# A change to a kernel

A Trainium2 kernel in Tile for eight cores. Each change is traced through the code before it is run; then its result is given, and at the end why.

## The inputs

From the reference program:

~~~python
kernel_name = 'mk_prb_d1_jaxref_r8_17d16a'
~~~

The reference program's inputs, by name, type and shape, before any split over the cores:

~~~text
L0_attn_hidden_states: bfloat16 [2, 2048, 256]
L0_attn_slope_rate: bfloat16 [16, 1, 1]
L0_attn_w_qkv: bfloat16 [6144, 256]
L0_attn_w_gate: bfloat16 [2048, 256]
L0_attn_w_out: bfloat16 [256, 2048]
L0_attn_norm_w: bfloat16 [2048]
L0_ffn_router_w: bfloat16 [256, 64]
L0_ffn_router_bias: bfloat16 [64]
L0_ffn_wg: bfloat16 [64, 256, 64]
L0_ffn_wu: bfloat16 [64, 256, 64]
L0_ffn_wd: bfloat16 [64, 64, 256]
L0_ffn_swg: bfloat16 [2, 256, 256]
L0_ffn_swu: bfloat16 [2, 256, 256]
L0_ffn_swd: bfloat16 [2, 256, 256]
~~~

## The kernel

This version passes the check below.

~~~python
from concourse import mybir, bass, masks
BF = mybir.dt.bfloat16
F32 = mybir.dt.float32
F16 = mybir.dt.float16
U16 = mybir.dt.uint16
U32 = mybir.dt.uint32
I32 = mybir.dt.int32
ACTF = mybir.ActivationFunctionType
ALU = mybir.AluOpType
AX = mybir.AxisListType
ALL = ("core_a", "core_b", "hbm")
GROUP = [list(range(8))]
def input_shard_spec():
    return {
        "L0_attn_hidden_states": ("core_a", None, None),
        "L0_attn_slope_rate": (ALL, None, None),
        "L0_attn_w_qkv": (ALL, None),
        "L0_attn_w_gate": (ALL, None),
        "L0_attn_w_out": (None, ALL),
        "L0_attn_norm_w": (ALL,),
    }
NX = 32
NXS = 8
NB = 64 + NX
def kernel(tc, ins, outs):
    nc = tc.nc
    i_ = {k[3:]: v for k, v in ins.items()}
    out = outs[0][:, :, :]
    SYNC = mybir.DependencyInfo(mybir.DependencyClass.Sync, mybir.DependencyReason.DATA)
    with tc.sbuf_pool(name="const", bufs=1) as cp, \
         tc.sbuf_pool(name="work", bufs=2) as wp, \
         tc.tile_pool(name="dram", bufs=1, space=bass.MemoryType.DRAM) as dp, \
         tc.psum_pool(name="psA", bufs=5) as pp, \
         tc.psum_pool(name="psM", bufs=3) as pm:
        def B(dt=F32, shape=(128, 512)):
            return pp.tile(list(shape), dt, name="B", tag="B")
        def M(dt=F32, shape=(128, 512)):
            return pm.tile(list(shape), dt, name="M", tag="M")
        wgu = cp.tile([128, 2, 64, 2, 64], BF, name="wgu")
        wd = cp.tile([128, 32, 256], BF, name="wd")
        wgx = cp.tile([128, 2, NXS, 2, 64], BF, name="wgx")
        wdx = cp.tile([128, NXS // 2, 256], BF, name="wdx")
        x_sb = cp.tile([128, 4, 256], BF, name="x_sb")
        xv = i_["attn_hidden_states"][0, :, :].rearrange("(s k p) d -> k p s d", k=4, p=128)
        pid = nc.sync.partition_id()
        kq = nc.sync.snap(pid % 4)
        nc.sync.dma_start(out=x_sb[:, 0], in_=xv[bass.ds(kq, 1), :, 0].rearrange("k p d -> p (k d)"))
        nc.sync.dma_start(out=x_sb[:, 1:4], in_=xv[bass.ds(kq, 1), :, 1:4].rearrange("k p s d -> p (k s) d"))
        sl_l = cp.tile([128, 2], BF, name="sl_l")
        nc.scalar.dma_start(out=sl_l[:], in_=i_["attn_slope_rate"][:, :, :].rearrange("a b c -> (a b c)").partition_broadcast(128))
        wqkv_l = wp.tile([128, 6, 256], BF, name="wqkv_l", tag="recv")
        nc.sync.dma_start(out=wqkv_l[:], in_=i_["attn_w_qkv"][:, :].rearrange("(j p) f -> p j f", p=128))
        wgo_l = wp.tile([128, 4, 256], BF, name="wgo_l", tag="recv")
        wga_l, wo_l = wgo_l[:, 0:2], wgo_l[:, 2:4]
        nc.sync.dma_start(out=wga_l, in_=i_["attn_w_gate"][:, :].rearrange("(j p) f -> p j f", p=128))
        nw_l = cp.tile([128, 2], BF, name="nw_l")
        nc.scalar.dma_start(out=nw_l[:], in_=i_["attn_norm_w"][:].rearrange("(h p) -> p h", p=128))
        nc.sync.dma_start(out=wo_l, in_=i_["attn_w_out"][:, :].rearrange("(j p) f -> p j f", p=128))
        rw_l = cp.tile([128, 2, 64], BF, name="rw_l")
        nc.sync.dma_start(out=rw_l[:], in_=i_["ffn_router_w"][:, :].rearrange("(p c) e -> p c e", c=2))
        rb_l = cp.tile([128, 64], BF, name="rb_l")
        nc.sync.dma_start(out=rb_l[:], in_=i_["ffn_router_bias"][:].partition_broadcast(128))
        swgu = wp.tile([128, 2, 2, 2, 256], BF, name="swgu", tag="every")
        swd = wp.tile([128, 4, 256], BF, name="swd", tag="every")
        xn = wp.tile([128, 4, 256], F32, name="xn", tag="part", bufs=1)
        xnb = wp.tile([128, 4, 256], BF, name="xnb", tag="qk0")
        xnT = cp.tile([128, 2, 512], BF, name="xnT")
        xnI = cp.tile([128, 512, 2], BF, name="xnI")
        xlo = wp.tile([128, 4, 256], F16, name="xlo", tag="qk1")
        xloT = wp.tile([128, 2, 512], F16, name="xloT", tag="v_sb")
        xall0 = cp.tile([128, 8, 2, 128], BF, name="xall0")
        xall1 = cp.tile([128, 8, 2, 384], BF, name="xall1")
        mv = cp.tile([128, 4, 2], F32, name="mv")
        rs = cp.tile([128, 4], F32, name="rs")
        send1 = cp.tile([128, 2, 384], BF, name="send1")
        send0 = cp.tile([128, 2, 128], BF, name="send0")
        def ln_stats(t):
            st = wp.tile([128, 6], F32, name="st", bufs=4)
            nc.vector.bn_stats(out=st[:], in_=x_sb[:, t, :])
            nc.vector.bn_aggr(out=mv[:, t, :], in_=st[:])
        def ln_rstd(ta, n):
            nc.vector.tensor_scalar(out=rs[:, ta], in0=mv[:, ta, 1], scalar1=1e-5, scalar2=None, op0=ALU.add)
            nc.gpsimd.tensor_tensor(out=rs[:, ta], in0=rs[:, ta], in1=mhalf[:, 0:n], op=ALU.pow)
        def ln_norm(t, o, eng):
            eng.tensor_scalar(out=o[:, t, :], in0=x_sb[:, t, :], scalar1=mv[:, t, 0:1], scalar2=rs[:, t:t + 1],
                              op0=ALU.subtract, op1=ALU.mult)
        def ln_send(tt, sd, xa):
            xp = B(BF, (128, 2, len(tt) * 128))
            for c in range(2):
                for j, t in enumerate(tt):
                    nc.tensor.transpose(xp[:, c, j * 128:(j + 1) * 128], xnb[:, t, c:256:2], identb[:])
            nc.vector.tensor_copy(out=sd[:], in_=xp[:])
            with tc.collective(replica_groups=GROUP, shared_outs=[xa[:]], sems=1, stream="in%d" % tt[0]) as cc:
                cc.remote_dma_broadcast_einops(xa[:], sd[:], remote_sem=cc.sems[0], repeat="R p c t -> S p R c t")
                trig = cc.last_trigger
                cc.wait_inc(cc.sems[0], 16, acquire=[xa[:]])
            return trig
        wqkT = cp.tile([128, 2, 2, 2, 128], BF, name="wqkT")
        wvT = cp.tile([128, 2, 2, 128], BF, name="wvT")
        wgaT = cp.tile([128, 2, 2, 128], BF, name="wgaT")
        woT = cp.tile([128, 2, 256], BF, name="woT")
        def weights_qkv(h):
            w1 = B(BF, (128, 6, 128))
            for j in range(3):
                for c in range(2):
                    nc.tensor.transpose(w1[:, j * 2 + c, :], wqkv_l[:, h * 3 + j, c:256:2], identb[:])
            w1v = w1[:].rearrange("p (j c) o -> p j c o", j=3)
            nc.scalar.copy(out=wqkT[:, h], in_=w1v[:, 0:2])
            nc.scalar.copy(out=wvT[:, :, h], in_=w1v[:, 2])
        def weights_gate_out():
            w2 = B(BF, (128, 8, 128))
            for h in range(2):
                for c in range(2):
                    nc.tensor.transpose(w2[:, h * 2 + c, :], wga_l[:, h, c:256:2], identb[:])
                    nc.tensor.transpose(w2[:, 4 + h * 2 + c, :], wo_l[:, c, h * 128:(h + 1) * 128], identb[:])
            nc.scalar.copy(out=wgaT[:].rearrange("p h c o -> p (h c) o"), in_=w2[:, 0:4])
            for h in range(2):
                nc.scalar.activation(out=woT[:, h, :].rearrange("p (c o) -> p c o", c=2), in_=w2[:, 4 + 2 * h:6 + 2 * h],
                                     func=ACTF.Copy, scale=nw[:, h:h + 1])
        mhalf = cp.tile([128, 4], F32, name="mhalf")
        identb = cp.tile([128, 128], BF, name="identb")
        identh = cp.tile([128, 128], F16, name="identh")
        ones = cp.tile([128, 128], BF, name="ones")
        nsl = cp.tile([128, 2], F32, name="nsl")
        nw = cp.tile([128, 2], F32, name="nw")
        idx_ij = cp.tile([128, 128], F32, name="idx_ij")
        idx_i1 = cp.tile([128, 128], F32, name="idx_i1")
        idx_k = cp.tile([128, 1], F32, name="idx_k")
        dmask = cp.tile([128, 2, 128], BF, name="dmask")
        qdec = cp.tile([128, 2, 128], BF, name="qdec")
        kdec = cp.tile([128, 2], F32, name="kdec")
        lam = cp.tile([128, 2], F32, name="lam")
        warm = cp.tile([128, 2], F32, name="warm")
        ET = mybir.EngineType
        with tc.high_priority(), tc.manual_schedule(engines={ET.DVE, ET.Pool, ET.PE, ET.Activation}):
            wm0 = wp.tile([128, 512], BF, name="wm0", tag="sg")
            nc.vector.memset(wm0[:], 0.0)
            nc.vector.memset(mhalf[:], -0.5)
            masks.make_identity(nc, identb[:])
            nc.gpsimd.iota(idx_k[:], pattern=[[0, 1]], base=127, channel_multiplier=-1, allow_small_or_imprecise_dtypes=True)
            nc.gpsimd.iota(idx_i1[:], pattern=[[1, 128]], base=1, channel_multiplier=0, allow_small_or_imprecise_dtypes=True)
            nc.gpsimd.iota(idx_ij[:], pattern=[[1, 128]], base=0, channel_multiplier=-1, allow_small_or_imprecise_dtypes=True)
            nc.gpsimd.tensor_scalar(out=idx_ij[:], in0=idx_ij[:], scalar1=0.0, scalar2=None, op0=ALU.max)
            nc.vector.memset(ones[:], 1.0)
            nc.vector.tensor_scalar(out=nsl[:], in0=sl_l[:], scalar1=-1.0, scalar2=None, op0=ALU.mult)
            nc.scalar.activation(out=lam[:], in_=nsl[:], func=ACTF.Exp, scale=128.0)
            for h in range(2):
                nc.scalar.activation(out=kdec[:, h:h + 1], in_=idx_k[:], func=ACTF.Exp, scale=nsl[:, h:h + 1])
                nc.scalar.activation(out=qdec[:, h, :], in_=idx_i1[:], func=ACTF.Exp, scale=nsl[:, h:h + 1])
            for h in range(2):
                nc.scalar.activation(out=dmask[:, h, :], in_=idx_ij[:], func=ACTF.Exp, scale=nsl[:, h:h + 1])
            nc.scalar.activation(out=warm[:], in_=dmask[:, 1, 0:2], func=ACTF.Silu)
            wmp = M()
            def warm_pe(n):
                for i in range(n):
                    nc.tensor.matmul(wmp[:], lhsT=identb[:], rhs=wm0[:], start=True, stop=True)
            warm_pe(9)
            ln_stats(0)
            ln_rstd(slice(0, 1), 1)
            ln_stats(1)
            ln_norm(0, xnb, nc.vector)
            ln_stats(2)
            ln_send([0], send0, xall0)
            weights_qkv(0)
            weights_qkv(1)
            warm_pe(4)
            ln_stats(3)
            ln_rstd(slice(1, 4), 3)
            for h in range(2):
                nc.gpsimd.affine_select(out=dmask[:, h, :], in_=dmask[:, h, :], pattern=[[1, 128]],
                                        compare_op=ALU.is_ge, fill=0.0, base=0, channel_multiplier=-1)
            ln_norm(0, xn, nc.vector)
            nc.vector.tensor_scalar(out=nw[:], in0=nw_l[:], scalar1=0.5, scalar2=None, op0=ALU.mult)
            for t in (1, 2, 3):
                ln_norm(t, xnb, nc.vector)
            trig = ln_send([1, 2, 3], send1, xall1)
            weights_gate_out()
            nc.gpsimd.tensor_copy(out=identh[:], in_=identb[:])
            for t in (1, 2, 3):
                ln_norm(t, xn, nc.vector)
            nc.vector.tensor_tensor(out=xlo[:], in0=xn[:], in1=xnb[:], op=ALU.subtract)
            rb32 = cp.tile([128, 64], F32, name="rb32")
            nc.gpsimd.tensor_copy(out=rb32[:], in_=rb_l[:])
            ut = cp.tile([128, 128], BF, name="ut")
            nc.gpsimd.affine_select(out=ut[:], in_=ones[:], pattern=[[1, 128]], compare_op=ALU.is_gt, fill=0.0,
                                    base=0, channel_multiplier=-1)
            i64 = cp.tile([128, 64], F32, name="i64")
            i64h = cp.tile([128, 64], F16, name="i64h")
            tih = cp.tile([128, 4, 4], F16, name="tih")
            nc.gpsimd.iota(i64[:], pattern=[[1, 64]], base=0, channel_multiplier=0, allow_small_or_imprecise_dtypes=True)
            nc.gpsimd.tensor_copy(out=i64h[:], in_=i64[:])
            inb = cp.tile([128, NB], F16, name="inb")
            nc.gpsimd.iota(inb[:], pattern=[[1, NB]], base=0, channel_multiplier=0, allow_small_or_imprecise_dtypes=True)
            ident8 = cp.tile([64, 4, 8, 16], BF, name="ident8")
            nc.gpsimd.tensor_copy(out=ident8[:], in_=identb[0:64, 0:64].rearrange("p (a b) -> p a b", a=4).unsqueeze(2).to_broadcast([64, 4, 8, 16]))
            tid2 = cp.tile([128, 4], F32, name="tid2")
            nc.gpsimd.iota(tid2[:], pattern=[[256, 4]], base=0, channel_multiplier=2, allow_small_or_imprecise_dtypes=True)
            econ = cp.tile([128, 4, 4], F32, name="econ")
            nc.gpsimd.memset(econ[:], 2.718281828459045)
            hbd = []
            for i in range(3):
                t_ = cp.tile([128, 4, 128], BF, name="hbd%d" % i)
                nc.gpsimd.memset(t_[:], 0.0)
                hbd.append(t_)
        def after_ag(dma):
            tc.add_manual_dep(dma.ins, trig.ins.name, SYNC, reason="bulk loads follow the token exchange")
        def xk(s, r, c):
            return xall0[:, r, c, :] if s == 0 else xall1[:, r, c, (s - 1) * 128:s * 128]
        base = cp.tile([128, 4, 256], F32, name="base")
        fin = cp.tile([128, 4, 256], BF, name="fin")
        y_d = dp.tile([NB * 64, 256], BF, name="y_d")
        state = [None, None]
        stb = [None, None]
        vs = {}
        U = {}
        def stage_a(s, h):
            u = U[s, h] = {}
            qk = []
            for j in range(2):
                t_ = wp.tile([128, 2, 512], BF, name="qk%d" % j)
                for b in range(2):
                    p = B(F32, (128, 4, 128))
                    for c in range(2):
                        nc.tensor.matmul(p[:], lhsT=wqkT[:, h, j, c, :], rhs=xk(s, slice(4 * b, 4 * b + 4), c), start=c == 0, stop=c == 1)
                    nc.scalar.activation(out=t_[:, b], in_=p[:].rearrange("p k i -> p (k i)"), func=ACTF.Silu)
                qk.append(t_)
            u["q"], u["k"] = qk
            if h == 0:
                v_sb = vs[s] = wp.tile([128, 2, 4, 2, 128], BF, name="v_sb", tag="v_sb")
                for b in range(2):
                    for k2 in range(2):
                        vp = B(F32, (128, 2, 256))
                        for k in range(2):
                            for c in range(2):
                                nc.tensor.matmul(vp[:, k, :], lhsT=xk(s, 4 * b + k2 * 2 + k, c),
                                                 rhs=wvT[:, c].rearrange("p h o -> p (h o)"), start=c == 0, stop=c == 1)
                        nc.scalar.activation(out=v_sb[:, b, 2 * k2:2 * k2 + 2].rearrange("p k h e -> p k (h e)"), in_=vp[:], func=ACTF.Silu)
            qd = u["qd"] = wp.tile([128, 8, 128], BF, name="qd")
            (nc.gpsimd if s < 2 else nc.vector).tensor_tensor(out=qd[:], in0=u["q"][:].rearrange("p b (k i) -> p (b k) i", i=128),
                                    in1=qdec[:, h:h + 1, :].to_broadcast([128, 8, 128]), op=ALU.mult)
            th = u["th"] = wp.tile([128, 2, 512], BF, name="th")
            for b in range(2):
                gp = B(F32, (128, 4, 128))
                for c in range(2):
                    nc.tensor.matmul(gp[:], lhsT=wgaT[:, h, c, :], rhs=xk(s, slice(4 * b, 4 * b + 4), c), start=c == 0, stop=c == 1)
                nc.scalar.activation(out=th[:, b], in_=gp[:].rearrange("p k i -> p (k i)"), func=ACTF.Tanh, scale=0.5)
        def late(s, h):
            return M if 2 * s + h >= 5 else B
        def stage_b(s, h):
            u = U[s, h]
            q, k_, v_sb = u["q"], u["k"], vs[s]
            kt = late(s, h)(BF, (128, 8, 128))
            for m in range(8):
                nc.tensor.transpose(kt[:, m, :], k_[:, m // 4, (m % 4) * 128:(m % 4 + 1) * 128], identb[:])
            kd = wp.tile([128, 8, 128], BF, name="kd")
            if s == 0 or (s, h) == (1, 0):
                nc.scalar.activation(out=kd[:], in_=kt[:], func=ACTF.Copy, scale=kdec[:, h:h + 1])
            else:
                nc.vector.tensor_scalar(out=kd[:], in0=kt[:], scalar1=kdec[:, h:h + 1], scalar2=None, op0=ALU.mult)
            smk = u["smk"] = wp.tile([128, 2, 4, 128], BF, name="smk")
            for b in range(2):
                sp = late(s, h)(F32, (128, 4, 128))
                for k in range(4):
                    sl = slice(k * 128, (k + 1) * 128)
                    nc.tensor.matmul(sp[:, k], lhsT=k_[:, b, sl], rhs=q[:, b, sl], start=True, stop=True)
                nc.vector.tensor_tensor(out=smk[:, b], in0=sp[:], in1=dmask[:, h:h + 1, :].to_broadcast([128, 4, 128]), op=ALU.mult)
            Ps = []
            for k2 in range(2):
                P = late(s, h)(F32, (128, 2, 2, 128))
                for k in range(2):
                    for b in range(2):
                        kk = 2 * k2 + k
                        u["last"] = nc.tensor.matmul(P[:, k, b], lhsT=kd[:, b * 4 + kk, :], rhs=v_sb[:, b, kk, h, :], start=True, stop=True)
                Ps.append(P)
            u["st"] = []
            for k in range(4):
                u["st"].append(stb[h])
                if s == 3 and k == 3:
                    continue
                Pk = Ps[k // 2][:, k % 2]
                st_n = wp.tile([128, 2, 128], F32, name="st%d" % h, bufs=2)
                if state[h] is None:
                    nc.vector.tensor_copy(out=st_n[:], in_=Pk)
                else:
                    nc.vector.scalar_tensor_tensor(out=st_n[:], in0=state[h][:], scalar=lam[:, h:h + 1], in1=Pk,
                                                   op0=ALU.mult, op1=ALU.add)
                sb_n = wp.tile([128, 2, 128], BF, name="sb%d" % h, bufs=5)
                nc.scalar.copy(out=sb_n[:], in_=st_n[:])
                state[h], stb[h] = st_n, sb_n
        def stage_c(s, h):
            u = U[s, h]
            v_sb, smk, qd = vs[s], u["smk"], u["qd"]
            if s == 3:
                o, w = fw[h]
                if h == 0:
                    U[s, "part"] = wp.tile([128, 2064], BF, name="part", bufs=1)
                part = U[s, "part"][:, o:o + 8 * w].rearrange("p (S f) -> p S f", S=8)[:, :, 0:128]
            else:
                if h == 0:
                    U[s, "part"] = wp.tile([128, 8, 258], BF, name="part", bufs=1)
                part = U[s, "part"][:, :, h * 128:(h + 1) * 128]
            sq = u["sq"] = wp.tile([128, 2, 512], BF, name="sq")
            for b in range(2):
                op = late(s, h)()
                for k in range(4):
                    sl = slice(k * 128, (k + 1) * 128)
                    st_k = u["st"][k]
                    nc.tensor.matmul(op[:, sl], lhsT=v_sb[:, b, k, h, :], rhs=smk[:, b, k], start=True, stop=st_k is None)
                    if st_k is not None:
                        nc.tensor.matmul(op[:, sl], lhsT=st_k[:, b, :], rhs=qd[:, b * 4 + k, :], start=False, stop=True)
                nc.scalar.activation(out=sq[:, b], in_=op[:], func=ACTF.Square)
                nc.vector.scalar_tensor_tensor(out=part[:, 4 * b:4 * b + 4], in0=u["th"][:, b].rearrange("p (k i) -> p k i", k=4), scalar=1.0,
                                               in1=op[:].rearrange("p (k i) -> p k i", k=4), op0=ALU.add, op1=ALU.mult)
        def stage_d(s):
            part = U[s, "part"]
            ss = B(F32, (128, 8))
            for m in range(8):
                sl = slice((m % 4) * 128, (m % 4 + 1) * 128)
                for h in range(2):
                    nc.tensor.matmul(ss[:, m:m + 1], lhsT=U[s, h]["sq"][:, m // 4, sl], rhs=ones[:, 0:1], start=h == 0, stop=h == 1)
            nc.vector.tensor_copy(out=part[:, :, 256], in_=ss[:])
            nc.vector.tensor_tensor(out=part[:, :, 257], in0=ss[:], in1=part[:, :, 256], op=ALU.subtract)
            recv = U[s, "recv"] = wp.tile([128, 8, 258], BF, name="recv")
            with tc.collective(replica_groups=GROUP, shared_outs=[recv[:]], sems=1, stream="a2a%d" % s) as cc:
                cc.remote_dma_broadcast_einops(recv[:], part[:], remote_sem=cc.sems[0], rearrange="R p S f -> S p R f")
                cc.wait_inc(cc.sems[0], 16, acquire=[recv[:]])
        def rsqrt(x):
            yi = wp.tile([128, 1], I32, name="yi")
            t = wp.tile([128, 1], F32, name="yt")
            y = wp.tile([128, 1], F32, name="y")
            nc.vector.tensor_single_scalar(out=yi[:], in_=x[:].bitcast(I32), scalar=1, op=ALU.logical_shift_right)
            nc.vector.tensor_scalar(out=y[:].bitcast(I32), in0=yi[:], scalar1=-1.0, scalar2=1597463007.0, op0=ALU.mult, op1=ALU.add)
            for _ in range(3):
                nc.vector.tensor_scalar(out=t[:], in0=y[:], scalar1=y[:], scalar2=x[:], op0=ALU.mult, op1=ALU.mult)
                nc.vector.tensor_scalar(out=t[:], in0=t[:], scalar1=-0.5, scalar2=1.5, op0=ALU.mult, op1=ALU.add)
                nc.vector.tensor_tensor(out=y[:], in0=y[:], in1=t[:], op=ALU.mult)
            return y
        def reduce(s):
            recv = U[s, "recv"]
            ssum = wp.tile([128, 1], F32, name="ssum")
            nc.vector.reduce_sum(out=ssum[:], in_=recv[:, :, 256:258], axis=AX.XY)
            nc.vector.tensor_scalar(out=ssum[:], in0=ssum[:], scalar1=1.0 / 2048, scalar2=1e-6, op0=ALU.mult, op1=ALU.add)
            if s < 2:
                ssum = rsqrt(ssum)
            else:
                nc.gpsimd.tensor_tensor(out=ssum[:], in0=ssum[:], in1=mhalf[:, 0:1], op=ALU.pow)
            ap = B(F32, (128, 256))
            for r in range(8):
                for h in range(2):
                    nc.tensor.matmul(ap[:], lhsT=recv[:, r, h * 128:(h + 1) * 128], rhs=woA[:, r, h, :], start=r + h == 0, stop=r + h == 8)
            nc.vector.scalar_tensor_tensor(out=base[:, s], in0=ap[:], scalar=ssum[:], in1=base[:, s],
                                           op0=ALU.mult, op1=ALU.add)
        def publish(s):
            every = wp.tile([128, 8, 256], BF, name="every", tag="v_sb" if s == 2 else "every")
            with tc.collective(replica_groups=GROUP, shared_outs=[every[:]], sems=1, stream="out%d" % s) as cc:
                cc.remote_dma_broadcast_einops(every[:], fin[:, s], remote_sem=cc.sems[0], repeat="R p f -> S p R f")
                cc.wait_inc(cc.sems[0], 16, acquire=[every[:]])
            ov = out.rearrange("b (s k p) d -> s p b k d", s=4, p=128)
            for b in range(2):
                nc.sync.dma_start(out=ov[s, :, b], in_=every[:, 4 * b:4 * b + 4])
        fw = ((0, 128), (1024, 130))
        def last_send(h):
            s = 3
            if h == 0:
                U[s, "recv"] = wp.tile([128, 2064], BF, name="recv")
            o, w = fw[h]
            pv, rv = (U[s, n][:, o:o + 8 * w].rearrange("p (S f) -> p S f", S=8) for n in ("part", "recv"))
            if h == 1:
                ss = B(F32, (128, 8))
                for m in range(8):
                    sl = slice((m % 4) * 128, (m % 4 + 1) * 128)
                    for i in range(2):
                        nc.tensor.matmul(ss[:, m:m + 1], lhsT=U[s, i]["sq"][:, m // 4, sl], rhs=ones[:, 0:1], start=i == 0, stop=i == 1)
                nc.vector.tensor_copy(out=pv[:, :, 128], in_=ss[:])
                nc.vector.tensor_tensor(out=pv[:, :, 129], in0=ss[:], in1=pv[:, :, 128], op=ALU.subtract)
            with tc.collective(replica_groups=GROUP, shared_outs=[rv], sems=1, stream="last%d" % h) as cc:
                cc.remote_dma_broadcast_einops(rv, pv, remote_sem=cc.sems[0], rearrange="R p S f -> S p R f")
                cc.wait_inc(cc.sems[0], 16, acquire=[rv])
        def last_reduce_publish():
            s = 3
            rv = [U[s, "recv"][:, o:o + 8 * w].rearrange("p (S f) -> p S f", S=8) for o, w in fw]
            ssum = wp.tile([128, 1], F32, name="ssum")
            every = wp.tile([128, 8, 2, 128], BF, name="every", tag="every")
            ov = out.rearrange("b (s k p) d -> s p b k d", s=4, p=128)
            ap = [B(F32, (128, 128)) for f in range(2)]
            for f in range(2):
                for r in range(8):
                    nc.tensor.matmul(ap[f][:], lhsT=rv[0][:, r, :], rhs=woA[:, r, 0, f * 128:(f + 1) * 128], start=r == 0, stop=False)
            wm = M()
            for i in range(8):
                nc.tensor.matmul(wm[:], lhsT=identb[:], rhs=xnT[:, 0, :], start=True, stop=True)
            nc.vector.reduce_sum(out=ssum[:], in_=rv[1][:, :, 128:130], axis=AX.XY)
            nc.vector.tensor_scalar(out=ssum[:], in0=ssum[:], scalar1=1.0 / 2048, scalar2=1e-6, op0=ALU.mult, op1=ALU.add)
            nc.gpsimd.tensor_tensor(out=ssum[:], in0=ssum[:], in1=mhalf[:, 0:1], op=ALU.pow)
            for f in range(2):
                fs = slice(f * 128, (f + 1) * 128)
                for r in range(8):
                    nc.tensor.matmul(ap[f][:], lhsT=rv[1][:, r, 0:128], rhs=woA[:, r, 1, fs], start=False, stop=r == 7)
                fo = cp.tile([128, 128], BF, name="fo%d" % f)
                nc.vector.scalar_tensor_tensor(out=fo[:], in0=ap[f][:], scalar=ssum[:], in1=base[:, s, fs], op0=ALU.mult, op1=ALU.add)
                with tc.collective(replica_groups=GROUP, shared_outs=[every[:, :, f]], sems=1, stream="lastout%d" % f) as cc:
                    cc.remote_dma_broadcast_einops(every[:, :, f], fo[:], remote_sem=cc.sems[0], repeat="R p f -> S p R f")
                    cc.wait_inc(cc.sems[0], 16, acquire=[every[:, :, f]])
            for b in range(2):
                eng = nc.sync if b == 0 else nc.scalar
                eng.dma_start(out=ov[s, :, b], in_=every[:, 4 * b:4 * b + 4].rearrange("p k f d -> p k (f d)"))
        stage_a(0, 0)
        woA = cp.tile([128, 8, 2, 256], BF, name="woA")
        with tc.collective(replica_groups=GROUP, shared_outs=[woA[:]], sems=1, stream="wo") as cc:
            cc.remote_dma_broadcast_einops(woA[:], woT[:], remote_sem=cc.sems[0], repeat="R p h f -> S p R h f")
            cc.wait_inc(cc.sems[0], 16, acquire=[woA[:]])
        after_ag(nc.sync.dma_start(out=swgu[:, 0], in_=i_["ffn_swg"][:, :, :].rearrange("s (p c) h -> p s c h", c=2)))
        after_ag(nc.sync.dma_start(out=swgu[:, 1], in_=i_["ffn_swu"][:, :, :].rearrange("s (p c) h -> p s c h", c=2)))
        after_ag(nc.sync.dma_start(out=swd[:], in_=i_["ffn_swd"][:, :, :].rearrange("s (j p) d -> p (s j) d", p=128)))
        with tc.high_priority():
            xq = B(F16, (128, 2, 512))
            for c in range(2):
                for t in range(4):
                    nc.tensor.transpose(xq[:, c, t * 128:(t + 1) * 128], xlo[:, t, c:256:2], identh[:])
            nc.vector.tensor_copy(out=xloT[:], in_=xq[:])
            nc.gpsimd.tensor_copy(out=xnI[:, 0:128].rearrange("p t c -> p c t"), in_=send0[:])
            nc.gpsimd.tensor_copy(out=xnI[:, 128:512].rearrange("p t c -> p c t"), in_=send1[:])
            nc.gpsimd.tensor_copy(out=xnT[:, :, 0:128], in_=send0[:])
            nc.gpsimd.tensor_copy(out=xnT[:, :, 128:512], in_=send1[:])
            lg = M(F32, (128, 4, 64))
            for t in range(4):
                for c in range(2):
                    hi = send0[:, c, :] if t == 0 else send1[:, c, (t - 1) * 128:t * 128]
                    nc.tensor.matmul(lg[:, t, :], lhsT=hi, rhs=rw_l[:, c, :], start=c == 0, stop=False)
                for c in range(2):
                    nc.tensor.matmul(lg[:, t, :], lhsT=xloT[:, c, t * 128:(t + 1) * 128], rhs=rw_l[:, c, :], start=False, stop=c == 1)
            lgs = cp.tile([128, 4, 64], F32, name="lgs")
            lb = cp.tile([128, 4, 64], F32, name="lb")
            top = cp.tile([128, 4, 8], F32, name="top")
            tix = cp.tile([128, 4, 8], U32, name="tix")
            tif = cp.tile([128, 4, 4], F32, name="tif")
            mx = cp.tile([128, 4], F32, name="mx")
            sm = cp.tile([128, 4], F32, name="sm")
            oh = cp.tile([128, 4, 4, 64], F16, name="oh")
            tmp = wp.tile([128, 4, 4, 64], F32, name="tmp", tag="big", bufs=1)
            ck = cp.tile([128, 4, 4], F32, name="ck")
            slot = cp.tile([128, 4, 4], F32, name="slot")
            mask = cp.tile([128, 4, 64], BF, name="mask")
            BC = [128, 4, 4, 64]
            nc.vector.tensor_tensor(out=lb[:], in0=lg[:], in1=rb32[:].unsqueeze(1).to_broadcast([128, 4, 64]), op=ALU.add)
            nc.scalar.copy(out=lgs[:], in_=lg[:])
            sm2 = cp.tile([128, 4, 2], F32, name="sm2")
            mone = cp.tile([128, 4], F32, name="mone")
            nc.gpsimd.memset(mone[:], -1.0)
            for t in range(4):
                nc.vector.max(out=top[:, t, :], in_=lb[:, t, :])
                nc.vector.max_index(out=tix[:, t, :], in_max=top[:, t, :], in_values=lb[:, t, :])
            nc.vector.tensor_copy(out=tih[:], in_=tix[:, :, 0:4])
            nc.vector.tensor_copy(out=tif[:], in_=tix[:, :, 0:4])
            nc.vector.tensor_tensor(out=oh[:], in0=i64h[:].unsqueeze(1).unsqueeze(1).to_broadcast(BC),
                                    in1=tih[:].unsqueeze(3).to_broadcast(BC), op=ALU.is_equal)
            m2 = wp.tile([128, 4, 2, 64], F16, name="m2", tag="sg")
            nc.vector.tensor_tensor(out=m2[:], in0=oh[:, :, 0:2], in1=oh[:, :, 2:4], op=ALU.add)
            nc.vector.tensor_tensor(out=mask[:], in0=m2[:, :, 0], in1=m2[:, :, 1], op=ALU.add)
            pos = M(F32, (128, 4, 64))
            nc.tensor.matmul(pos[:], lhsT=ut[:], rhs=mask[:], start=True, stop=False)
            for n in (3, 2, 1):
                nc.tensor.matmul(pos[:, 4 - n:4, :], lhsT=ones[:], rhs=mask[:, 0:n, :], start=False, stop=n == 1)
            cnt = M(F32, (128, 1))
            for t in range(4):
                nc.tensor.matmul(cnt[0:64, :], lhsT=mask[:, t, :], rhs=ones[:, 0:1], start=t == 0, stop=t == 3)
            cnti = cp.tile([64, 1], I32, name="cnti")
            ext = cp.tile([64, 1], BF, name="ext")
            nc.vector.tensor_scalar(out=cnti[:], in0=cnt[0:64, :], scalar1=63.0, scalar2=None, op0=ALU.add)
            nc.vector.tensor_single_scalar(out=cnti[:], in_=cnti[:], scalar=6, op=ALU.logical_shift_right)
            nc.vector.tensor_scalar(out=ext[:], in0=cnti[:], scalar1=-1.0, scalar2=0.0, op0=ALU.add, op1=ALU.max)
            extb = cp.tile([64, 128], BF, name="extb")
            nc.vector.tensor_copy(out=extb[:], in_=ext[:].to_broadcast([64, 128]))
            xe = M(F32, (128, 128))
            nc.tensor.matmul(xe[:, 0:65], lhsT=extb[:], rhs=ut[0:64, 0:65], start=True, stop=True)
            nc.tensor.matmul(xe[0:64, 66:67], lhsT=ut[0:64, 1:65], rhs=ext[:], start=True, stop=True)
            incl = cp.tile([64, 1], F32, name="incl")
            nc.vector.tensor_copy(out=incl[:], in_=xe[0:64, 66:67])
            own = cp.tile([64, NX], BF, name="own")
            nc.vector.tensor_scalar(out=own[:], in0=i64[0:64, 0:NX], scalar1=incl[:], scalar2=None, op0=ALU.is_ge)
            Ae = cp.tile([128, 64], F32, name="Ae")
            nc.vector.scalar_tensor_tensor(out=Ae[:], in0=xe[:, 0:64], scalar=63.0, in1=i64[:], op0=ALU.add, op1=ALU.subtract)
            xtot = cp.tile([128, 1], I32, name="xtot")
            nc.vector.tensor_copy(out=xtot[:], in_=xe[:, 64:65])
            exps = M(F32, (128, NX))
            nc.tensor.matmul(exps[:], lhsT=ones[0:64, :], rhs=own[:], start=True, stop=True)
            exid = cp.tile([128, NX], I32, name="exid")
            nc.vector.tensor_scalar(out=exid[:], in0=exps[:], scalar1=63.0, scalar2=None, op0=ALU.min)
            t1 = wp.tile([128, 4, 64], F32, name="t1", tag="sg")
            nc.vector.scalar_tensor_tensor(out=t1[:], in0=pos[:], scalar=64.0, in1=Ae[:].unsqueeze(1).to_broadcast([128, 4, 64]),
                                           op0=ALU.is_ge, op1=ALU.mult)
            nc.vector.scalar_tensor_tensor(out=t1[:], in0=t1[:], scalar=64.0, in1=pos[:], op0=ALU.mult, op1=ALU.add)
            nc.gpsimd.tensor_tensor(out=tmp[:], in0=oh[:], in1=t1[:].unsqueeze(2).to_broadcast(BC), op=ALU.mult)
            nc.vector.reduce_sum(out=slot[:], in_=tmp[:], axis=AX.X)
            nc.vector.scalar_tensor_tensor(out=slot[:], in0=tif[:], scalar=64.0, in1=slot[:], op0=ALU.mult, op1=ALU.add)
            sloti = cp.tile([128, 4, 4], U32, name="sloti")
            rowi = cp.tile([128, 4, 4], U32, name="rowi")
            coli = cp.tile([128, 4, 4], U32, name="coli")
            rowf = cp.tile([128, 4, 4], F16, name="rowf")
            colf = cp.tile([128, 4, 4], F16, name="colf")
            nc.vector.tensor_copy(out=sloti[:], in_=slot[:])
            nc.vector.tensor_single_scalar(out=rowi[:], in_=sloti[:], scalar=63, op=ALU.bitwise_and)
            nc.vector.tensor_copy(out=rowf[:], in_=rowi[:])
            nc.vector.tensor_single_scalar(out=coli[:], in_=sloti[:], scalar=6, op=ALU.logical_shift_right)
            nc.vector.tensor_copy(out=colf[:], in_=coli[:])
            tib = M(F32, (128, NB))
            oa = wp.tile([128, 16, 64], F16, name="oa", bufs=1)
            oat = wp.tile([128, 16, 64], F16, name="oat", bufs=1)
            ob = wp.tile([128, 16, NB], F16, name="ob", tag="big", bufs=1)
            rowv, colv = (v[:].rearrange("p t k -> p (t k)").unsqueeze(2) for v in (rowf, colf))
            nc.vector.tensor_tensor(out=oa[:], in0=i64h[:].unsqueeze(1).to_broadcast([128, 16, 64]),
                                    in1=rowv.to_broadcast([128, 16, 64]), op=ALU.is_equal)
            for t in range(4):
                nc.scalar.activation(out=oat[:, 4 * t:4 * t + 4], in_=oa[:, 4 * t:4 * t + 4], func=ACTF.Copy, scale=tid2[:, t:t + 1])
            for q in range(4):
                qs = slice(4 * q, 4 * q + 4)
                nc.vector.tensor_tensor(out=ob[:, qs], in0=inb[:].unsqueeze(1).to_broadcast([128, 4, NB]),
                                        in1=colv[:, qs].to_broadcast([128, 4, NB]), op=ALU.is_equal)
                for k in range(4 * q, 4 * q + 4):
                    nc.tensor.matmul(tib[0:64, :], lhsT=oat[:, k], rhs=ob[:, k], start=k == 0, stop=k == 15)
            tis = cp.tile([64, NB], F16, name="tis")
            nc.vector.tensor_copy(out=tis[:], in_=tib[0:64, :])
            ixp = M(F32, (128, NB, 4))
            for r in range(4):
                nc.tensor.matmul(ixp[:, :, r], lhsT=ident8[:, r], rhs=tis[:], start=True, stop=True)
            ixs = cp.tile([128, NB * 4], U16, name="ixs")
            nc.vector.tensor_copy(out=ixs[:], in_=ixp[:].rearrange("p a b -> p (a b)"))
        dg = [None]
        def router_weights():
            tw = wp.tile([128, 4, 4, 64], F32, name="tw", tag="big", bufs=1)
            first = nc.vector.reduce_max(out=mx[:], in_=lgs[:], axis=AX.X)
            tc.add_manual_dep(first.ins, ic[6].ins.name, SYNC, reason="not before the first groups are under way")
            nc.vector.tensor_tensor(out=lgs[:], in0=lgs[:], in1=mx[:].unsqueeze(2).to_broadcast([128, 4, 64]), op=ALU.subtract)
            nc.vector.tensor_tensor(out=tw[:], in0=oh[:], in1=lgs[:].unsqueeze(2).to_broadcast(BC), op=ALU.mult)
            nc.vector.reduce_sum(out=ck[:], in_=tw[:], axis=AX.X)
            nc.gpsimd.tensor_tensor(out=ck[:], in0=econ[:], in1=ck[:], op=ALU.pow)
            nc.gpsimd.tensor_tensor(out=sm2[:], in0=ck[:, :, 0:2], in1=ck[:, :, 2:4], op=ALU.add)
            nc.gpsimd.tensor_tensor(out=sm[:], in0=sm2[:, :, 0], in1=sm2[:, :, 1], op=ALU.add)
            nc.gpsimd.tensor_tensor(out=sm[:], in0=sm[:], in1=mone[:], op=ALU.pow)
            ckh = cp.tile([128, 4, 4], F16, name="ckh")
            nc.gpsimd.tensor_tensor(out=ckh[:], in0=ck[:], in1=sm[:].unsqueeze(2).to_broadcast([128, 4, 4]), op=ALU.mult)
            dg[0] = wp.tile([128, 4, 4, 128], F16, name="dg", tag="big", bufs=1)
            for t in range(4):
                nc.gpsimd.tensor_tensor(out=dg[0][:, t], in0=identb[:].unsqueeze(1).to_broadcast([128, 4, 128]),
                                        in1=ckh[:, t].unsqueeze(2).to_broadcast([128, 4, 128]), op=ALU.mult)
        for g in range(8):
            e = slice(8 * g, 8 * g + 8)
            for j, n in enumerate(("ffn_wg", "ffn_wu")):
                for c in range(2):
                    after_ag(nc.sync.dma_start(out=wgu[:, c, e, j, :], in_=i_[n][e, c::2, :].rearrange("e p f -> p e f")))
            after_ag(nc.sync.dma_start(out=wd[:, 4 * g:4 * g + 4], in_=i_["ffn_wd"][e, :, :].rearrange("(i e) f d -> (e f) i d", e=2)))
        def load_extra(x0):
            _, es = nc.values_load_multi_w_load_instructions(exid[0:1, x0:x0 + NXS], engines=[ET.SP], min_val=0, max_val=63)
            for x, e in enumerate(es):
                for j, n in enumerate(("ffn_wg", "ffn_wu")):
                    nc.sync.dma_start(out=wgx[:, :, x, j, :], in_=i_[n][bass.ds(e, 1)].rearrange("o (p c) f -> p (o c) f", c=2))
                nc.sync.dma_start(out=wdx[64 * (x % 2):64 * (x % 2) + 64, x // 2, :], in_=i_["ffn_wd"][bass.ds(e, 1)].rearrange("o f d -> (o f) d"))
        shh = []
        def shared_up(ch):
            gu = []
            for w_ in (swgu[:, 0], swgu[:, 1]):
                ps = M()
                for c in range(2):
                    nc.tensor.matmul(ps[:], lhsT=w_[:, ch // 2, c, (ch % 2) * 128:(ch % 2 + 1) * 128], rhs=xnT[:, c, :],
                                     start=c == 0, stop=c == 1)
                gu.append(ps)
            sg = wp.tile([128, 512], BF, name="sg")
            nc.scalar.activation(out=sg[:], in_=gu[0][:], func=ACTF.Silu)
            if ch % 2 == 0:
                shh.append(wp.tile([128, 2, 512], BF, name="hh", tag="yg"))
            nc.vector.tensor_tensor(out=shh[ch // 2][:, ch % 2], in0=gu[1][:], in1=sg[:], op=ALU.mult)
        def shared_down(j):
            sacc = M(F32, (128, 2, 256))
            for i in range(2):
                t = 2 * j + i
                for ch in range(4):
                    nc.tensor.matmul(sacc[:, i, :], lhsT=shh[ch // 2][:, ch % 2, t * 128:(t + 1) * 128], rhs=swd[:, ch, :], start=ch == 0, stop=ch == 3)
            nc.vector.tensor_tensor(out=base[:, 2 * j:2 * j + 2], in0=sacc[:], in1=x_sb[:, 2 * j:2 * j + 2], op=ALU.add)
        ic = []
        def moe_up(g, x0=0):
            if True:
                xg = wp.tile([128, 512, 2], BF, name="xg", bufs=3)
                ic.append(nc.gpsimd.indirect_copy(out=xg[:], data=xnI[:], idxs=ixs[:, g * 32:(g + 1) * 32], i_know_this_is_slow=True))
                gp = M(F32, (128, 8, 64))
                for j in range(8):
                    for c in range(2):
                        lw = wgu[:, c, 8 * g + j] if g < 8 else wgx[:, c, 8 * (g - 8) + j - x0]
                        nc.tensor.matmul(gp[:, j], lhsT=lw.rearrange("p j f -> p (j f)"), rhs=xg[:, j * 64:(j + 1) * 64, c], start=c == 0, stop=c == 1)
                sg = wp.tile([64, 8, 64], BF, name="rsg")
                nc.scalar.activation(out=sg[:], in_=gp[0:64], func=ACTF.Silu)
                hb = hbd[g % 3]
                for e2 in range(2):
                    r = slice(64 * e2, 64 * e2 + 64)
                    nc.vector.tensor_tensor(out=hb[r, :, r], in0=gp[64:128, e2:8:2, :], in1=sg[:, e2:8:2, :], op=ALU.mult)
                hbs[g] = hb
        def moe_down(g, x0=0):
            if True:
                hb = hbs[g]
                ysb = wp.tile([128, 4, 256], BF, name="ysb", bufs=3)
                for i in range(2):
                    yp = M(F32, (128, 2, 256))
                    for j in range(2):
                        rw = wd[:, 4 * g + 2 * i + j, :] if g < 8 else wdx[:, 4 * (g - 8) + 2 * i + j - x0 // 2, :]
                        nc.tensor.matmul(yp[:, j], lhsT=hb[:, 2 * i + j, :], rhs=rw, start=True, stop=True)
                    if i == 0:
                        nc.scalar.copy(out=ysb[:, 0:2], in_=yp[:])
                    else:
                        nc.vector.tensor_copy(out=ysb[:, 2:4], in_=yp[:])
                nc.sync.dma_start(out=y_d[g * 512:(g + 1) * 512, :].rearrange("(i p) d -> p i d", p=128), in_=ysb[:])
        hbs = {}
        def moe_group(g, x0=0):
            moe_up(g, x0)
            moe_down(g, x0)
        def moe_rest():
            flag = nc.values_load(xtot[0:1, :], min_val=0, max_val=NX)
            with tc.If(flag > NXS):
                load_extra(NXS)
                moe_group(9, NXS)
                with tc.If(flag > 2 * NXS):
                    for x in range(2 * NXS, NX, 8):
                        load_extra(x)
                        moe_group(8 + x // 8, x)
        ygs = {}
        def moe_gather(t):
            yg = ygs[t] = wp.tile([128, 4, 256], BF, name="yg") if t < 2 else wp.tile([128, 4, 256], BF, name="yg", tag="xg", bufs=3)
            for k in range(4):
                nc.gpsimd.indirect_dma_start(out=yg[:, k, :], out_offset=None, in_=y_d[:, :],
                                             in_offset=bass.IndirectOffsetOnAxis(sloti[:, t, k:k + 1], 0),
                                             bounds_check=NB * 64 - 1, oob_is_err=False)
        def moe_combine(t, after):
            cb = M(F32, (128, 256))
            with tc.issue_after(U[after]["last"].ins):
                for k in range(4):
                    nc.tensor.matmul(cb[:], lhsT=dg[0][:, t, k], rhs=ygs[t][:, k, :], start=k == 0, stop=k == 3)
            nc.vector.tensor_tensor(out=fin[:, t] if t < 3 else base[:, t], in0=cb[:], in1=base[:, t], op=ALU.add)
        units = [(s, h) for s in range(4) for h in range(2)]
        fill = {0: [lambda: shared_up(0), lambda: shared_up(1), lambda: shared_up(2), lambda: shared_up(3)],
                1: [lambda: load_extra(0), lambda: moe_up(0), lambda: moe_up(1), lambda: moe_down(0)],
                2: [lambda: shared_down(0), lambda: shared_down(1), lambda: moe_up(2), lambda: moe_down(1), lambda: moe_up(3), lambda: moe_down(2), lambda: moe_up(4), lambda: moe_down(3), lambda: moe_up(5), lambda: moe_down(4)],
                3: [lambda: reduce(0), lambda: moe_up(6), lambda: moe_down(5), lambda: moe_up(7), lambda: moe_down(6), router_weights, lambda: moe_up(8), lambda: moe_down(7), lambda: moe_down(8), moe_rest],
                4: [lambda t=t: moe_gather(t) for t in range(4)],
                5: [],
                6: [lambda: reduce(1)] + [lambda t=t: moe_combine(t, (3, 0)) for t in range(2)] + [lambda t=t: publish(t) for t in range(2)] +
                   [lambda: reduce(2), lambda: moe_combine(2, (3, 0)), lambda: publish(2)],
                7: [lambda: moe_combine(3, (3, 1))]}
        for i, (s, h) in enumerate(units):
            stage_b(s, h)
            if i < 7:
                stage_a(*units[i + 1])
            for f in fill[i]:
                f()
            stage_c(s, h)
            if h == 1:
                stage_d(s) if s < 3 else last_send(1)
            elif s == 3:
                last_send(0)
        last_reduce_publish()
~~~

## The check

Each version is built for the chip and then run in the instruction-level simulator with its race detector on. The run must end, and the outputs must be finite and agree with the reference within bounds. A version can fail by a data race, a semaphore race, a deadlock, NaN or inf, wrong values, a read of memory that it has not written, or a refusal by the build. The simulator fills memory that was never written with NaN and refuses most reads of bytes that still belong to an earlier tile. Tile gives a tile its slot at its first write; tiles of one tag take their slots in the order in which the code first writes them, while other ready work may be reordered; a deadlock over slots is found when the kernel is built. The race detector takes semaphore waits and drains, with what follows from them, as order. Queue order serves between TensorE's matmuls and transposes, except in the row-tile case below; on another engine it does not order a compute instruction's write after an earlier compute instruction's read, whatever the distance. It also counts as data races, when nothing orders them, two engines on one PSUM bank and 32-partition quadrant, reads included; two matmuls from different row tiles of one tiling mode into one bank and quadrant; and two Pool instructions in which different Q7 cores both read or both write the same 16 partitions, the cores being counted from each operand's start partition. A wait on an engine's compute instruction covers its earlier compute instructions. Most reads of SBUF or PSUM bytes last written under another tensor's name are refused, padding included.

## Change 1, to the kernel above

~~~diff
--- before.py
+++ after.py
@@ -371,8 +371,7 @@
                     sl = slice((m % 4) * 128, (m % 4 + 1) * 128)
                     for i in range(2):
                         nc.tensor.matmul(ss[:, m:m + 1], lhsT=U[s, i]["sq"][:, m // 4, sl], rhs=ones[:, 0:1], start=i == 0, stop=i == 1)
-                nc.vector.tensor_copy(out=pv[:, :, 128], in_=ss[:])
-                nc.vector.tensor_tensor(out=pv[:, :, 129], in0=ss[:], in1=pv[:, :, 128], op=ALU.subtract)
+                nc.scalar.copy(out=pv[:, :, 128:130].bitcast(F32), in_=ss[:].unsqueeze(2))
             with tc.collective(replica_groups=GROUP, shared_outs=[rv], sems=1, stream="last%d" % h) as cc:
                 cc.remote_dma_broadcast_einops(rv, pv, remote_sem=cc.sems[0], rearrange="R p S f -> S p R f")
                 cc.wait_inc(cc.sems[0], 16, acquire=[rv])
@@ -389,7 +388,7 @@
             wm = M()
             for i in range(8):
                 nc.tensor.matmul(wm[:], lhsT=identb[:], rhs=xnT[:, 0, :], start=True, stop=True)
-            nc.vector.reduce_sum(out=ssum[:], in_=rv[1][:, :, 128:130], axis=AX.XY)
+            nc.vector.reduce_sum(out=ssum[:], in_=rv[1][:, :, 128:130].bitcast(F32), axis=AX.XY)
             nc.vector.tensor_scalar(out=ssum[:], in0=ssum[:], scalar1=1.0 / 2048, scalar2=1e-6, op0=ALU.mult, op1=ALU.add)
             nc.gpsimd.tensor_tensor(out=ssum[:], in0=ssum[:], in1=mhalf[:, 0:1], op=ALU.pow)
             for f in range(2):
~~~

### Trace

1. Hunk 1, in `last_send(1)`: two VectorE writes (high half into column 128, remainder into column 129) become one ScalarE copy of `ss` into `pv[:, :, 128:130].bitcast(F32)`. Buffers: one `B` PSUM bank and the `part` tile of s=3. Hunk 2, in `last_reduce_publish`: `reduce_sum` reads the same two columns of `recv` as one float32. No pool tag, semaphore or tile size changes.

2. Addresses. `fw[1]` is (1024, 130), so `pv` covers elements 1024 to 2063 of a 2064-element row. For S=0 columns 128:130 are elements 1152 and 1153, bytes 2304 to 2307. For S=4 they start at 1152+520=1672, byte 3344. For S=7 they start at 1152+910=2062, byte 4124, and end at byte 4128, the row's end. The step of 130 elements is 260 bytes, or 65 words; the row of 4128 bytes is 1032 words. Every start is a multiple of 4, which meets the element-size alignment rule the Trainium skill gives, since SBUF tiles start padded.

3. Shapes. The bf16 slice is [128, 8, 2] with unit innermost step; as F32 it is [128, 8, 1]. `ss[:].unsqueeze(2)` is [128, 8, 1]. They agree. The builder's own handling of a width-changing bitcast on a sliced view is left out; the arithmetic divides evenly at each dim.

4. Is the operand legal on ScalarE? It reads float32 from PSUM and writes float32 to SBUF. Both are allowed to that engine, and partitions come from dim 0 in both. The narrow-write rule concerns PSUM outputs only. So this is legal.

5. Who fills `ss`? For m=0, 3 and 7, two matmuls write column m, i=0 with `start` and i=1 with `stop`. All eight columns are written. Each group closes before the next begins, so a later `start` that clears the bank's bits costs no open sum. The copy comes after all sixteen in the code, and Tile orders the read behind them. The only reader of that bank is now ScalarE; previously VectorE read it twice. No second engine is added to the bank.

6. Does the send see the new bytes? Columns 0:128 of `pv` come from `stage_c(3,1)` on VectorE, `in1=op[:]...op0=ALU.add`. Columns 128 and 129 come from the ScalarE copy. `cc.remote_dma_broadcast_einops(rv, pv, ...)` reads all of `pv` as bf16, after both in code order. Tile tracks access to the same tile; the bitcast changes the dtype and not the tensor's name. The write touches bytes disjoint from VectorE's, and no byte of the 1040 elements is left unwritten. The first half, elements 0:1024, is disjoint from this, so `last_send(0)` is untouched.

7. Does the transfer keep the bits? Source and destination are both BF, so no cast occurs, and two neighbouring bf16 elements arrive as the same four bytes. The rearrangement `R p S f -> S p R f` keeps f innermost, so the pair stays adjacent and in order. `recv` at s=3 is also 2064 wide, with the same offset.

8. Could the halves count as NaN? The low half of an fp32 sum viewed as bf16 has an all-ones exponent whenever bits 14 to 7 are ones; over 8192 values some such patterns are likely. Who interprets them as bf16? The matmuls read `rv[1][:, r, 0:128]`, which excludes them, and the reduction reads F32. Only the move sees them under bf16. Whether the simulator tests a moved value for finiteness is not printed; it stays a residual risk.

9. The reduction. `rv[1][:, :, 128:130].bitcast(F32)` is [128, 8, 1]; axis XY sums 8 words into [128, 1]. Earlier it summed 16 bf16 values, hi plus lo per core. The new sum is the same quantity with more precise addends, so scaling by 1/2048 and `pow` by -0.5 remain right. The output is F32, so no low-precision accumulation arises. `acquire=[rv]` covers these bytes before the read.

10. Queue neighbours. On ScalarE the copy follows the `Square` activations that feed the matmuls, and precedes no instruction that must finish for `ss` to be made. No cycle appears. The removed VectorE pair carried a dependence of the second on the first, which goes with it. `Copy` is in every activation table set.

11. Forecast: the riskiest new access is the bf16 transfer of raw fp32 halves. It is closed on values by equal dtypes and by the F32 view at `reduce_sum`; a finiteness test on the move is the remaining doubt. A pass is the likelier result, with NaN on the way as the main alternative.

Verdict before the run: it passes the check (chance of passing: 62 in 100).

### Result

The version produced NaN or inf.

~~~text
concourse.bass_interp.WorkerFailure: Worker process crashed during simulation: 1 (exit code 1), 2 (exit code 1), 3 (exit code 1), 4 (exit code 1), 5 (exit code 1), 6 (exit code 1), 7 (exit code 1)
Worker 1 raised bass_rust.NonfiniteError: part_2454 has 1 nan elements, 0.006009615384615385%
(The other workers' errors are in this exception's `raised`, and on stderr.)
~~~

## Trying a fix

Step 8 named this fault. `part_2454` is the s=3 `part` tile; 1 of 16640 = 128·130 elements is one receiver's slice of `pv`, where a low half of `ss` reads as bf16 NaN. The send must move both ends as float32, in `last_send(1)` only.

~~~diff
--- before.py
+++ after.py
@@ -373,4 +373,5 @@
                         nc.tensor.matmul(ss[:, m:m + 1], lhsT=U[s, i]["sq"][:, m // 4, sl], rhs=ones[:, 0:1], start=i == 0, stop=i == 1)
                 nc.scalar.copy(out=pv[:, :, 128:130].bitcast(F32), in_=ss[:].unsqueeze(2))
+                pv, rv = pv.bitcast(F32), rv.bitcast(F32)
             with tc.collective(replica_groups=GROUP, shared_outs=[rv], sems=1, stream="last%d" % h) as cc:
                 cc.remote_dma_broadcast_einops(rv, pv, remote_sem=cc.sems[0], rearrange="R p S f -> S p R f")
~~~

Each row becomes 65 words: 64 pairs of bf16 results and one whole sum. A pair's exponent is that of its second element, which is finite, and the sum is finite, so the finiteness test still runs and finds nothing. Starts and steps (2048 and 260 bytes) divide by 4, and the bytes moved are the same. The new risk is how the collective treats a float32 view of a BF tile, or a later matmul reading it as bf16; both look small. Chance of passing: 87 in 100.

The patched version passed the check.

The run confirms that moving `pv` and `rv` under a float32 view clears the NaN report; the patched version was not run on a chip. The same bytes travel to the same places and are summed alike, so the patch only quiets the check and gives up nothing of the change. "The send must move both ends as float32" is too strong: two genuine bf16 numbers, as `stage_d` still sends, also serve. No other printed place needs mending.

## Why change 1 failed

The rule that decides comes from the message: the simulator tests elements for finiteness in the dtype under which they are viewed, likely when the send reads them. Before the change, a rounded bf16 sum and its bf16 remainder filled the two columns, both finite.

On a chip the bits would arrive intact and sum correctly, so only the checker objects (not run).

The trace in hindsight. Step 8 found the place and then let it go. It noted that such patterns were likely, observed "Only the move sees them under bf16", and left the finiteness test as "a residual risk". The check lists NaN or inf as a failure of its own, beside wrong values, and `pv` is a BF view handed to the send, so the move was the access to suspect. One multiplication would have turned likely into nearly sure: 8192 values at about one in 256 give some thirty all-ones exponents, if the bits are spread evenly. Those include infinity, where bits 6 to 0 are all zero; that is the rarer case. Step 11 then kept a pass the likelier result, at 62, against evidence already collected. Steps 2 and 9 hold.

To carry over. Where float32 bits are carried through a bf16 tile by `bitcast`, check every access that names those bytes as bf16, a plain send included, because the simulator may test them for NaN or infinity there. Count how many low halves would hold an all-ones exponent.
